# A change to a kernel

A Trainium2 kernel in raw Bass. Each change is traced through the code before it is run; then its result is given, and at the end why.

## The inputs

From the reference program:

~~~python
kernel_name = 'mk_sandwich_d1_jaxref_r8_0d89ff'
~~~

The reference program's inputs, by name, type and shape:

~~~text
L0_attn_x: float32 [16, 256, 128]
L0_attn_w_qkv: float32 [128, 384]
L0_attn_w_out: float32 [128, 128]
L0_attn_b_out: float32 [128]
L0_ffn_ln1_w: float32 [2, 128]
L0_ffn_ln1_b: float32 [2, 128]
L0_ffn_ln2_w: float32 [2, 128]
L0_ffn_ln2_b: float32 [2, 128]
L0_ffn_wq: float32 [2, 128, 128]
L0_ffn_wk: float32 [2, 128, 128]
L0_ffn_wv: float32 [2, 128, 128]
L0_ffn_wo: float32 [2, 128, 128]
L0_ffn_bq: float32 [2, 128]
L0_ffn_bk: float32 [2, 128]
L0_ffn_bv: float32 [2, 128]
L0_ffn_bo: float32 [2, 128]
L0_ffn_gate_w: float32 [2, 128, 8]
L0_ffn_gate_b: float32 [2, 8]
L0_ffn_e_w1: float32 [2, 8, 128, 512]
L0_ffn_e_b1: float32 [2, 8, 512]
L0_ffn_e_w2: float32 [2, 8, 512, 128]
L0_ffn_e_b2: float32 [2, 8, 128]
~~~

## The kernel

This version passes the check below. Parts that the changes do not touch are left out, as marked.

~~~python
from contextlib import ExitStack
import numpy as np
import concourse.bass as bass
from concourse import mybir
ALU = mybir.AluOpType
ACT = mybir.ActivationFunctionType
AX = mybir.AxisListType
F32 = mybir.dt.float32
BF16 = mybir.dt.bfloat16
I32 = mybir.dt.int32
P = 128
H = 16
HD = P // H
HG = 4
NG = H // HG
E = 8
TOP = 2
EPS = 1e-5
SCALE = float(HD) ** -0.5
MASKED = -1e30
TERM = [(0, 0), (0, 1), (0, 2), (1, 0), (1, 1), (2, 0)]
TERMS = len(TERM)
ROWS = TERMS * HD
SHIFT = P - 2
NPRE, NRSTD, NRES, NSPLIT = 4, 4, 14, 3
STACK_DMAS = TERMS
def need(eng, sem, value):
    if isinstance(value, int) and value <= 0:
        return
    eng.wait_ge(sem, value)
def build(nc, x_in, w_qk, w_v, w_o, b_qk, b_v, b_o, ln1, ln2, gate_w, gate_b, e_w1, e_b1, e_w2, e_b2, out):
    B, T, D = x_in.shape
    assert D == P and T == 2 * P and B % 2 == 0 and B >= 8
    L, _, _, DFF = e_w1.shape
    FC = DFF // P
    NT = B * 2
    pe, act, dve, pool, sp = nc.tensor, nc.scalar, nc.vector, nc.gpsimd, nc.sync
    with ExitStack() as ctx:
        def sb(name, shape, dt=F32):
            return ctx.enter_context(nc.sbuf_tensor(name, shape, dt))
        def sem(name):
            return ctx.enter_context(nc.semaphore(name))
        bank = [ctx.enter_context(nc.psum_tensor(f"bank{i}", [P, 512], F32)) for i in range(8)]
        max_bank, exp_bank = bank[0:2], bank[2:4]
        pv_bank, pre_bank, mid_bank, post_bank = bank[4:8]
        x_all = sb("x_all", [P, NT, P])
        f_all = sb("f_all", [P, NT, P])
        hT_all = sb("hT_all", [P, NT * P])
        wqk_s = sb("wqk_s", [P, 3, 2, P])
# ... lines 50 to 52 left out
        bv_s = sb("bv_s", [P, 3, P])
        bo_s = sb("bo_s", [P, 3, P])
        ln1_s = sb("ln1_s", [P, 3, 2])
        ln2_s = sb("ln2_s", [P, L, 2])
        gw_s = sb("gw_s", [P, L, E])
        gb_s = sb("gb_s", [P, L, E])
# ... lines 59 to 62 left out
        ident = sb("ident", [P, P])
# ... lines 64 to 68 left out
        pre_st = sb("pre_st", [P, 2, 6])
        pre_mv = sb("pre_mv", [P, 2, 2, 2])
        pre_r = sb("pre_r", [P, 2, 2])
        xn = sb("xn", [P, 2, 2, P])
        xT = sb("xT", [P, 2, T])
# ... lines 74 to 77 left out
        vaug = sb("vaug", [P, 2, 2, H, 32])
# ... lines 79 to 87 left out
        att = sb("att", [P, 2, 2, P])
        post_st = sb("post_st", [P, 2, 6])
        post_mv = sb("post_mv", [P, 2, 2, 2])
        post_r = sb("post_r", [P, 2, 2])
        st2 = sb("st2", [P, 2, 6])
        mv2 = sb("mv2", [P, 2, 2, 2])
        r2 = sb("r2", [P, 2, 2])
        hn = sb("hn", [P, 2, 2, P])
        hT = sb("hT", [P, 2, T])
        logits = sb("logits", [P, NT, E])
        hmean = sb("hmean", [P, B])
# ... lines 99 to 110 left out
        x_first, x_rest = sem("x_first"), sem("x_rest")
        small_ld = sem("small_ld")
        expert_ld = [sem("expert_ld0"), sem("expert_ld1")]
        pre_stats, pre_rstd, xn_ok = sem("pre_stats"), sem("pre_rstd"), sem("xn_ok")
        xT_ps, xT_sb, qk_ps, v_ps = sem("xT_ps"), sem("xT_sb"), sem("qk_ps"), sem("v_ps")
        qkf_sb, split, v_sb = sem("qkf_sb"), sem("split"), sem("v_sb")
# ... lines 117 to 119 left out
        maxT_ps, mT_sb = sem("maxT_ps"), sem("mT_sb")
        sT_ps, exp_done, sel_done, pv_ps, ot_sb = sem("sT_ps"), sem("exp_done"), sem("sel_done"), sem("pv_ps"), sem("ot_sb")
        o1_ps, attn_n, o2_ps, onT_sb, o3_ps = sem("o1_ps"), sem("attn_n"), sem("o2_ps"), sem("onT_sb"), sem("o3_ps")
        res, post_rstd = sem("res"), sem("post_rstd")
        hT_ps, hT_sb, hT_kept, lg_ps, lg_sb = sem("hT_ps"), sem("hT_sb"), sem("hT_kept"), sem("lg_ps"), sem("lg_sb")
# ... lines 125 to 127 left out
        cw_copied, cwT_ps, cwT_sb, b2_ps, b2_add = sem("cw_copied"), sem("cwT_ps"), sem("cwT_sb"), sem("b2_ps"), sem("b2_add")
        fin_v, fin_p, fin_n, fin_x, out_dma = sem("fin_v"), sem("fin_p"), sem("fin_n"), sem("fin_x"), sem("out_dma")
        SMALL = 12 * 16
# ... lines 131 to 133 left out
            def __init__(self, v, par, phase):
                self.v, self.par, self.phase = v, par, phase
                self.b = v - phase * B
        def item(step, d):
            n, par, phase, lo, hi = step
            if isinstance(n, int):
                v = n + d
                return Item(v, v % 2, v // B) if lo <= v < hi else None
            return Item(n + d, (par + d) % 2, phase)
        def group(step, k, lag):
            d, g = divmod(k - lag, NG)
            return item(step, d), g
        def run_steps(eng, slot, lo, hi):
            def peeled(a, b):
                for n in range(a, b):
                    for k in range(NG):
                        slot((n, n % 2, None, lo, hi), k)
# ... lines 151 to 160 left out
        def alone(eng):
            eng.sem_inc(waited, 1)
        def unit(i, g, u):
            return 12 * i.v + 3 * g + u + 1
        def stack_ready(i):
            return 8 * STACK_DMAS * (i.v + (2 if i.par == 0 else 1))
        def rows_ready(i, g):
            return 32 * i.v + 16 * (g // 2 + 1)
        def pe_max(i, g, u):
            p0 = HG * g
            if g == 0 and u == 0:
                pe.wait_ge(stack_dma[i.par], stack_ready(i))
            need(pe, max_done, unit(i, g, u) - 2)
            bk = max_bank[(g + u) % 2]
            q, k = stack[0:SHIFT, i.par, :, 0], stack[0:SHIFT, i.par, :, 1]
            if u == 0:
                o = bk[:].rearrange("p (h k) -> p h k", h=HG)
                nc.tensor.matmul(o, identb[:], maskneg[:], start=True, stop=False, skip_group_check=True)
                for h in range(HG):
                    m = nc.tensor.matmul(o[:, h], q[:, p0 + h, 0:P], k[:, p0 + h, 0:P],
                                         start=False, stop=True, skip_group_check=True)
            else:
                o = bk[:].rearrange("p (h k) -> p h k", h=2)
                nc.tensor.matmul(o[:, :, P:T], identb[:], maskneg[:, 0:2], start=True, stop=False,
                                 skip_group_check=True)
                for h in range(2):
                    hh = p0 + 2 * (u - 1) + h
                    m = nc.tensor.matmul(o[:, h], q[:, hh, P:T], k[:, hh, :],
                                         start=False, stop=True, skip_group_check=True)
            m.then_inc(max_ps, 1)
# ... lines 191 to 207 left out
        def pe_values(i, g, half):
            G = 4 * i.v + g
            if half == 0:
                need(pe, v_sb, i.v + 1)
                pe.wait_ge(sel_done, 2 * G + 2)
                need(pe, ot_sb, G)
            for h in range(2 * half, 2 * half + 2):
                head = HG * g + h
                o = pv_bank[32 * h:32 * h + 32, 0:T]
                nc.tensor.matmul(o, vaug[:, i.par, 0, head], prob0[:, g % 2, h], start=True, stop=False,
                                 skip_group_check=True)
                m = nc.tensor.matmul(o[:, P:T], vaug[:, i.par, 1, head], prob1[:, g % 2, h],
                                     start=False, stop=True, skip_group_check=True)
            if half == 1:
                m.then_inc(pv_ps, 1)
        def pe_max_T(i, g):
            G = 4 * i.v + g
            pe.wait_ge(negmax, 2 * G + 2)
            need(pe, mT_sb, G)
            o = mid_bank[0:2 * HG, 0:P].bitcast(BF16)
            for qb in range(2):
                m = nc.tensor.transpose(o[:, qb * P:(qb + 1) * P],
                                        mparts[:, g % 2, qb].rearrange("p a h -> p (a h)"), identb[:])
            m.then_inc(maxT_ps, 1)
        def pe_xT(i):
            pe.wait_ge(xn_ok, 2 * i.v + 2)
            need(pe, qkf_sb, 4 * i.v)
            for j in range(2):
                m = nc.tensor.transpose(pre_bank[:, j * P:(j + 1) * P], xn[:, i.par, j], ident[:])
            m.then_inc(xT_ps, 1)
        def pe_qk(i):
            pe.wait_ge(xT_sb, i.v + 1)
            for t in range(2):
                m = nc.tensor.matmul(pre_bank[:, t * T:(t + 1) * T], wqk_s[:, i.phase, t], xT[:, i.par],
                                     start=True, stop=True)
            m.then_inc(qk_ps, 1)
        def pe_v(i):
            need(pe, mT_sb, 4 * i.v - 2)
            for j in range(2):
                m = nc.tensor.matmul(mid_bank[:, j * P:(j + 1) * P], xT[:, i.par, j * P:(j + 1) * P],
                                     wv_s[:, i.phase], start=True, stop=True)
            m.then_inc(v_ps, 1)
        def pe_o1(i, qb):
            if qb == 0:
                pe.wait_ge(ot_sb, 4 * i.v + 4)
                need(pe, res, NRES * (i.v - 1) + 1)
                before = Item(i.v - 1, 1 - i.par, (i.v - 1) // B if isinstance(i.v, int) else i.phase)
                if before.phase > 0:
                    need(pe, hT_sb, before.v - B + 1)
            else:
                pe.wait_ge(attn_n, 4 * i.v + 2)
            for g in range(NG):
                m = nc.tensor.transpose(post_bank[:, g * P:(g + 1) * P], oT[:, i.par, g, qb * P:(qb + 1) * P],
                                        ident[:])
            m.then_inc(o1_ps, 1)
        def pe_o2(i):
            pe.wait_ge(attn_n, 4 * i.v + 4)
            for qb in range(2):
                m = nc.tensor.transpose(post_bank[:, qb * P:(qb + 1) * P], on[:, i.par, qb], ident[:])
            m.then_inc(o2_ps, 1)
        def pe_o3(i):
            pe.wait_ge(onT_sb, i.v + 1)
            for qb in range(2):
                m = nc.tensor.matmul(post_bank[:, qb * P:(qb + 1) * P], onT[:, i.par, qb * P:(qb + 1) * P],
                                     wo_s[:, i.phase], start=True, stop=True)
            m.then_inc(o3_ps, 1)
        def pe_hT(i):
            pe.wait_ge(res, NRES * i.v + NRES)
            for j in range(2):
                m = nc.tensor.transpose(post_bank[:, j * P:(j + 1) * P], hn[:, i.par, j], ident[:])
            m.then_inc(hT_ps, 1)
        def pe_logits(i):
            pe.wait_ge(hT_sb, i.v - B + 1)
            at = 4 * i.v + 11
            pe.wait_ge(mT_sb, min(at, 8 * B) if isinstance(at, int) else at)
            for j in range(2):
                m = nc.tensor.matmul(mid_bank[:, j * E:(j + 1) * E], hT[:, i.par, j * P:(j + 1) * P],
                                     gw_s[:, 0], start=True, stop=True)
            m.then_inc(lg_ps, 1)
        def pe_slot(step, k):
            cur, nxt, nxt2, old, older = (item(step, d) for d in (0, 1, 2, -1, -2))
            (ie, ge), (iv, gv), (im, gm) = group(step, k, 2), group(step, k, 3), group(step, k, 1)
            if cur:
                pe_max(cur, k, 0)
            if ie:
                pe_scores(ie, ge, 0)
            if k == 0 and nxt:
                pe_qk(nxt)
            if k == 3 and old:
                pe_o1(old, 0)
            if im:
                if k == 3 and nxt:
                    pe.wait_ge(v_sb, nxt.v + 1)
                if k == 0 and im.phase == 1:
                    need(pe, lg_sb, im.v - B - 1)
                pe_max_T(im, gm)
            if cur:
                pe_max(cur, k, 1)
            if ie:
                pe_scores(ie, ge, 1)
            if iv:
                pe_values(iv, gv, 0)
            if k == 0 and older:
                pe_o2(older)
            if k == 2 and older and older.phase > 0:
                pe_hT(older)
            if cur:
                pe_max(cur, k, 2)
            if ie:
                pe_scores(ie, ge, 2)
            if iv:
                pe_values(iv, gv, 1)
            if k == 0 and older:
                pe_o3(older)
            if k == 2 and nxt:
                pe_v(nxt)
            if k == 3 and nxt2:
                pe_xT(nxt2)
            if k == 3 and older and older.phase == 1:
                pe_logits(older)
            if k == 3 and old:
                pe_o1(old, 1)
        def act_exp(i, g, u):
            act.wait_ge(sT_ps, unit(i, g, u))
            if u == 0:
                need(act, pv_ps, 4 * i.v + g - 1)
            bk = exp_bank[(g + u) % 2]
            if u == 0:
                o, s = prob1[:, g % 2].rearrange("p h q -> p (h q)"), bk[:]
            else:
                o, s = prob0[:, g % 2, 2 * u - 2:2 * u].rearrange("p h q -> p (h q)"), bk[:]
            nc.scalar.activation(o, s, ACT.Exp, scale=SCALE).then_inc(exp_done, 1)
        def act_oT(i, g):
            act.wait_ge(pv_ps, 4 * i.v + g + 1)
            if g == 0:
                need(act, o1_ps, 2 * (i.v - 2) + 2)
            nc.scalar.copy(oT[:, i.par, g], pv_bank[:, 0:T]).then_inc(ot_sb, 1)
        def act_qk(i, t):
            if t == 0:
                act.wait_ge(qk_ps, i.v + 1)
                need(act, split, NSPLIT * (i.v - 1) + 1)
                need(act, stack_dma[i.par], stack_ready(i) - 16 * STACK_DMAS)
            for o in (qkf[:, t], parts[:, i.par, t, 0]):
                nc.scalar.activation(o, pre_bank[:, t * T:(t + 1) * T], ACT.Identity,
                                     bias=bqk_s[:, i.phase, t:t + 1]).then_inc(qkf_sb, 1)
        def act_part(i):
            act.wait_ge(split, NSPLIT * i.v + 1)
            nc.scalar.copy(parts[:, i.par, :, 1], rest[:]).then_inc(split, 1)
        def act_slot(step, k):
# ... lines 357 to 368 left out
            if k == 0 and older:
                act.wait_ge(o2_ps, older.v + 1)
                need(act, o3_ps, older.v - 1)
                nc.scalar.copy(onT[:, older.par], post_bank[:, 0:T]).then_inc(onT_sb, 1)
            if ie:
                act_exp(ie, ge, 2)
            if k == 0 and nxt:
                act_qk(nxt, 1)
            if k == 3 and nxt2:
                act.wait_ge(xT_ps, nxt2.v + 1)
                need(act, v_ps, nxt2.v - 1)
                nc.scalar.activation(xT[:, nxt2.par], pre_bank[:, 0:T], ACT.Identity,
                                     scale=ln1_s[:, nxt2.phase, 0:1], bias=ln1_s[:, nxt2.phase, 1:2])\
                  .then_inc(xT_sb, 1)
            if k == 2 and older and older.phase > 0:
                act.wait_ge(hT_ps, older.v - B + 1)
                need(act, hT_kept, older.v - B - 1)
                if older.phase == 1:
                    need(act, lg_ps, older.v - B - 1)
                else:
                    need(act, lg_sb, older.v - B - 1)
                nc.scalar.activation(hT[:, older.par], post_bank[:, 0:T], ACT.Identity,
                                     scale=ln2_s[:, older.phase - 1, 0:1], bias=ln2_s[:, older.phase - 1, 1:2])\
                  .then_inc(hT_sb, 1)
        def dve_reduce(i, g, u):
            dve.wait_ge(max_ps, unit(i, g, u))
            if u == 0:
                need(dve, negmax, 2 * (4 * i.v + g) - 2)
            bk = max_bank[(g + u) % 2]
            if u == 0:
                o, s = negm[:, g % 2, 0], bk[:].rearrange("p (h k) -> p h k", h=HG)
            else:
                o, s = negm[:, g % 2, 1, 2 * u - 2:2 * u], bk[:].rearrange("p (h k) -> p h k", h=2)
            nc.vector.tensor_reduce(o, s, AX.X, ALU.max, negate=True).then_inc(max_done, 1)
        def dve_split_max(i, g):
            G = 4 * i.v + g
            dve.wait_ge(max_done, unit(i, g, 2))
            need(dve, maxT_ps, G - 1)
            nc.vector.tensor_copy(mparts[:, g % 2, :, 0], negm[:, g % 2]).then_inc(negmax, 1)
            dve.wait_ge(negmax, 2 * G + 1)
            nc.vector.tensor_tensor(mparts[:, g % 2, :, 1], negm[:, g % 2], mparts[:, g % 2, :, 0],
                                    ALU.subtract).then_inc(negmax, 1)
        def dve_mT(i, g):
            dve.wait_ge(maxT_ps, 4 * i.v + g + 1)
            need(dve, row_dma[g % 2], rows_ready(i, g) - 16)
            nc.vector.tensor_copy(mT[:, g % 2], mid_bank[0:2 * HG, 0:P].bitcast(BF16)).then_inc(mT_sb, 1)
        def dve_norm(i, qb):
            dve.wait_ge(o1_ps, 2 * i.v + qb + 1)
            o = post_bank[:].rearrange("p (h c) -> p h c", c=32)
            need(dve, o2_ps, i.v - 1)
            nc.vector.reciprocal(rden[:, qb], o[:, :, HD]).then_inc(attn_n, 1)
            dve.wait_ge(attn_n, 4 * i.v + 2 * qb + 1)
            nc.vector.tensor_tensor(on[:, i.par, qb].rearrange("p (h d) -> p h d", d=HD), o[:, :, 0:HD],
                                    rden[:, qb].unsqueeze(2).to_broadcast([P, H, HD]),
                                    ALU.mult).then_inc(attn_n, 1)
        def dve_stats(src, st, mv, s, base):
            need(dve, s, base)
            alone(dve)
            for j in range(2):
                nc.vector.bn_stats(st[:, j], src[j]).then_inc(s, 1)
            dve.wait_ge(s, base + 2)
            alone(dve)
            for j in range(2):
                nc.vector.bn_aggr(mv[:, j], st[:, j]).then_inc(s, 1)
        def tiles(t, i):
            return [t[:, bass.ds(2 * i.b + j, 1), :].rearrange("p a d -> p (a d)") for j in range(2)]
        def pair(t, i):
            return t[:, bass.ds(2 * i.b, 2), :]
        def dve_normal(dst, src, mv, r, s, last=1):
            for j in range(2):
                nc.vector.tensor_scalar(dst[j], src[j], mv[:, j, 0:1], r[:, j:j + 1],
                                        ALU.subtract, ALU.mult).then_inc(s, last if j else 1)
        def dve_residual(i):
            base = NRES * i.v
            dve.wait_ge(o3_ps, i.v + 1)
            nc.vector.tensor_tensor(att[:, i.par], post_bank[:, 0:T].rearrange("p (j d) -> p j d", j=2),
                                    bo_s[:, i.phase:i.phase + 1].to_broadcast([P, 2, P]),
                                    ALU.add).then_inc(res, 1)
            dve.wait_ge(res, base + 1)
            if i.phase > 0:
                nc.vector.tensor_tensor(pair(f_all, i), pair(f_all, i), att[:, i.par], ALU.add).then_inc(res, 1)
            src = tiles(f_all, i) if i.phase > 0 else [att[:, i.par, j] for j in range(2)]
            need(dve, post_rstd, NRSTD * (i.v - 2) + 2)
            dve_stats(src, post_st, post_mv[:, i.par], res, base + (2 if i.phase > 0 else 1))
        def dve_after(i):
            base = NRES * i.v
            dve.wait_ge(post_rstd, NRSTD * i.v + (2 if i.phase == 0 else NRSTD))
            if i.phase > 0:
                need(dve, hT_ps, i.v - B - 1)
                dve_normal([hn[:, i.par, j] for j in range(2)], tiles(f_all, i), post_mv[:, i.par],
                           post_r[:, i.par], res, NRES - 7)
                return
            att_j = [att[:, i.par, j] for j in range(2)]
            dve_normal(att_j, att_j, post_mv[:, i.par], post_r[:, i.par], res)
            dve.wait_ge(res, base + 7)
            nc.vector.tensor_tensor(pair(x_all, i), pair(x_all, i), att[:, i.par], ALU.add).then_inc(res, 1)
            need(dve, post_rstd, NRSTD * (i.v - 2) + 4)
            dve_stats(tiles(x_all, i), st2, mv2[:, i.par], res, base + 8)
        def dve_slot(step, k):
            cur, nxt, nxt2, old, older, oldest = (item(step, d) for d in (0, 1, 2, -1, -2, -3))
            im, gm = group(step, k, 1)
            if k == 3 and nxt:
                dve.wait_ge(v_ps, nxt.v + 1)
                need(dve, pv_ps, 4 * (nxt.v - 2) + 4)
                for j in range(2):
                    m = nc.vector.tensor_tensor(
                        vaug[:, nxt.par, j, :, 0:HD],
                        mid_bank[:, j * P:(j + 1) * P].rearrange("p (h d) -> p h d", h=H),
                        bv_s[:, nxt.phase].rearrange("p (h d) -> p h d", h=H), ALU.add)
                m.then_inc(v_sb, 1)
            if k == 0 and oldest and oldest.phase == 1:
                dve.wait_ge(lg_ps, oldest.v - B + 1)
                nc.vector.tensor_tensor(pair(logits, oldest),
                                        mid_bank[:, 0:2 * E].rearrange("p (j e) -> p j e", j=2),
                                        gb_s[:, 0:1].to_broadcast([P, 2, E]), ALU.add).then_inc(lg_sb, 1)
            if k == 0 and older:
                dve_norm(older, 1)
            if k == 3 and older and older.phase == 2:
                dve.wait_ge(hT_sb, older.v - B + 1)
                nc.vector.tensor_reduce(hmean[:, bass.ds(older.b, 1)], hT[:, older.par], AX.X,
                                        ALU.add).then_inc(lg_sb, 1)
            if cur:
                dve_reduce(cur, k, 0)
            if im:
                dve_mT(im, gm)
            if cur:
                dve_reduce(cur, k, 1)
            if k == 2 and older:
                dve_after(older)
            if k == 3 and nxt2:
                dve.wait_ge(pre_rstd, 2 * nxt2.v + 2)
                need(dve, xT_ps, nxt2.v - 1)
                dve_normal([xn[:, nxt2.par, j] for j in range(2)],
                           tiles(x_all if nxt2.phase == 0 else f_all, nxt2), pre_mv[:, nxt2.par],
                           pre_r[:, nxt2.par], xn_ok)
            if k == 1 and older:
                dve_residual(older)
            if k == 3 and old:
                dve_norm(old, 0)
            if cur:
                dve_reduce(cur, k, 2)
                dve_split_max(cur, k)
            if k == 3 and older and older.phase == 0:
                dve.wait_ge(post_rstd, NRSTD * older.v + NRSTD)
                dve_normal(tiles(f_all, older), tiles(x_all, older), mv2[:, older.par], r2[:, older.par], res)
            if k == 1 and nxt2:
                if nxt2.phase == 0:
                    dve.wait_ge(*((x_first, 16) if isinstance(nxt2.v, int) and nxt2.v < 4 else (x_rest, 16)))
                elif nxt2.phase == 1:
                    dve.wait_ge(res, NRES * (nxt2.v - B) + NRES)
                elif isinstance(nxt2.v, int) and nxt2.b == 0:
                    dve.wait_ge(b2_add, B)
                need(dve, pre_rstd, 2 * (nxt2.v - 2) + 2)
                dve_stats(tiles(x_all if nxt2.phase == 0 else f_all, nxt2), pre_st, pre_mv[:, nxt2.par],
                          pre_stats, NPRE * nxt2.v)
        def pool_rstd(mv, r, s, base, last=1):
            alone(pool)
            nc.gpsimd.tensor_scalar(r, mv[:, :, 1], EPS, None, ALU.add).then_inc(s, 1)
            pool.wait_ge(s, base + 1)
            nc.gpsimd.tensor_tensor(r, r, power[:], ALU.pow).then_inc(s, last)
        def pool_select(i, g, u):
            pool.wait_ge(exp_done, unit(i, g, 2 * u))
            alone(pool)
            t = prob1[:, g % 2] if u == 0 else prob0[:, g % 2, :, 0:P]
            nc.gpsimd.affine_select(out=t, in_=t, compare_op=ALU.is_ge, fill=0.0, base=0,
                                    pattern=[[0, HG], [1, P]], channel_multiplier=-1).then_inc(sel_done, 1)
        def pool_rest(i):
            base = NSPLIT * i.v
            pool.wait_ge(qkf_sb, 4 * i.v + 4)
            need(pool, split, base)
            alone(pool)
            nc.gpsimd.tensor_tensor(rest[:], qkf[:], parts[:, i.par, :, 0], ALU.subtract).then_inc(split, 1)
        def pool_part(i):
            pool.wait_ge(split, NSPLIT * i.v + 2)
            alone(pool)
            nc.gpsimd.tensor_tensor(parts[:, i.par, :, 2], rest[:], parts[:, i.par, :, 1],
                                    ALU.subtract).then_inc(split, 1)
        def pool_slot(step, k):
            nxt, nxt2, older = (item(step, d) for d in (1, 2, -2))
            ie, ge = group(step, k, 2)
            if k == 2 and nxt2:
                pool.wait_ge(pre_stats, NPRE * nxt2.v + 4)
                need(pool, xn_ok, 2 * (nxt2.v - 2) + 2)
                pool_rstd(pre_mv[:, nxt2.par], pre_r[:, nxt2.par], pre_rstd, 2 * nxt2.v)
            if k == 2 and older:
                pool.wait_ge(res, NRES * older.v + (5 if older.phase == 0 else 6))
                pool_rstd(post_mv[:, older.par], post_r[:, older.par], post_rstd, NRSTD * older.v,
                          1 if older.phase == 0 else NRSTD - 1)
            if k == 3 and older and older.phase == 0:
                pool.wait_ge(res, NRES * older.v + 12)
                pool_rstd(mv2[:, older.par], r2[:, older.par], post_rstd, NRSTD * older.v + 2)
            if ie:
                pool_select(ie, ge, 0)
                pool_select(ie, ge, 1)
            if k == 0 and nxt:
                pool_rest(nxt)
            if k == 1 and nxt:
                pool_part(nxt)
            if k == 3 and older and older.phase > 0:
                pool.wait_ge(hT_sb, older.v - B + 1)
                nc.gpsimd.tensor_copy(hT_all[:, bass.ds(older.b * T, T)], hT[:, older.par]).then_inc(hT_kept, 1)
        def sp_stack(i):
            sp.wait_ge(split, NSPLIT * i.v + NSPLIT)
            need(sp, sT_ps, 12 * (i.v - 2) + 12)
            alone(sp)
            qk = parts[:, i.par].rearrange("p w a t -> p (w a) t")
            for t, (a, b) in enumerate(TERM):
                sp.dma_start(stack[t * HD:(t + 1) * HD, i.par].rearrange("p h w t -> p (h w) t"),
                             qk[:, a:b + 4:b + 3 - a]).then_inc(stack_dma[i.par], 16)
        def sp_slot(step, k):
            nxt = item(step, 1)
            im, gm = group(step, k, 1)
            if im:
                sp.wait_ge(mT_sb, 4 * im.v + gm + 1)
                alone(sp)
                need(sp, sT_ps, 12 * (im.v - 2) + 3 * gm + 3)
                alone(sp)
                sp.dma_start(stack[SHIFT:P, im.par, HG * gm:HG * (gm + 1), 0],
                             mT[:, gm % 2, :]).then_inc(row_dma[gm % 2], 16)
            if k == 2 and nxt:
                sp_stack(nxt)
        block = ctx.enter_context(nc.Block())
        RUNS = [(0, 2 * B), (2 * B, 3 * B)]
        G0 = 19
        def dve_gate(layer):
            n = [G0 * layer]
            if layer == 0:
                dve.wait_ge(lg_sb, B)
                N, lg = NT, logits[:]
            else:
                N = B
                dve.wait_ge(lg_sb, 2 * B)
                spread = gtmp[:, 0, 0:B]
                nc.vector.tensor_tensor(spread, hmean[:].unsqueeze(2).to_broadcast([P, B, E]),
                                        gw_s[:, 1:2].to_broadcast([P, B, E]), ALU.mult).then_inc(gate_p, 1)
                dve.wait_ge(gate_p, 2)
                lg = logits[:, 0:B]
                nc.vector.scalar_tensor_tensor(out=lg, in0=pre_bank[:, 0:B * E].rearrange("p (b e) -> p b e", e=E),
                                               scalar=1.0 / T, in1=gb_s[:, 1:2].to_broadcast([P, B, E]),
                                               op0=ALU.mult, op1=ALU.add).then_inc(gate_p, 1)
                dve.wait_ge(gate_p, 3)
            def step(ins):
                n[0] += 1
                ins.then_inc(gate_v, 1)
                dve.wait_ge(gate_v, n[0])
            def wide(i):
                return gsm[:, i, 0:N].unsqueeze(2).to_broadcast([P, N, E])
# ... lines 616 to 641 left out
        def act_gate(layer):
            act.wait_ge(gate_v, G0 * layer + 12)
            N = NT if layer == 0 else B
            nc.scalar.activation(gsm[:, 5, 0:N], gsm[:, 4, 0:N], ACT.Exp).then_inc(gate_a, 1)
        def pe_gate():
            pe.wait_ge(gate_p, 1)
            nc.tensor.matmul(pre_bank[:, 0:B * E], ones[:], gtmp[:, 0, 0:B].rearrange("p b e -> p (b e)"),
                             start=True, stop=True).then_inc(gate_p, 1)
        JOBS = (E, TOP)
        def jobs(layer, b):
            return B * E * layer + JOBS[layer] * b
        def pe_hidden(layer, b, e):
            j = jobs(layer, b) + e
            if layer == 1:
                pe.wait_ge(w1_got, j - B * E + 1)
            need(pe, gelu_done, FC * (j - 1))
            for c in range(FC):
                w = (w1_s, w1_job)[layer][:, e, c * P:(c + 1) * P]
                m = nc.tensor.matmul(bank[2 * (e % 2) + c // 2][:, (c % 2) * T:(c % 2 + 1) * T],
                                     w, hT_all[:, bass.ds(b * T, T)], start=True, stop=True)
                if c % 2:
                    m.then_inc(h_ps, 1)
        def pe_output(layer, b, e):
            j = jobs(layer, b) + e
            if layer == 1:
                pe.wait_ge(w2_got, j - B * E + 1)
            pe.wait_ge(gelu_done, FC * j + FC)
            need(pe, acc, 2 * (j - 1))
            for t in range(2):
                for c in range(FC):
                    m = nc.tensor.matmul(bank[4 + e % 2][:, t * P:(t + 1) * P],
                                         hid[:, e % 2, c, t * P:(t + 1) * P], (w2_s, w2_job)[layer][:, e, c],
                                         start=(c == 0), stop=(c == FC - 1))
            m.then_inc(y_ps, 1)
# ... lines 676 to 728 left out
        def dve_expert_w1(b, r):
            e = nc.vector.value_load(chosen[0:1, r, bass.ds(b, 1)], min_val=0, max_val=E - 1)
            need(dve, h_ps, 2 * jobs(1, b - 1) + 2 * r + 2 if not isinstance(b, int) or b > 0 else 0)
            alone(dve)
            nc.vector.tensor_copy(w1_job[:, r:r + 1], w1_s[:, bass.ds(e, 1)]).then_inc(w1_got, 1)
            return e
        def dve_expert_w2(b, r, e):
            need(dve, y_ps, jobs(1, b - 1) + r + 1 if not isinstance(b, int) or b > 0 else 0)
            alone(dve)
            nc.vector.tensor_copy(w2_job[:, r:r + 1], w2_s[:, bass.ds(e, 1)])
            nc.vector.tensor_copy(b1_job[:, r:r + 1], b1_s[:, 1, bass.ds(e, 1)]).then_inc(w2_got, 1)
# ... lines 740 to 742 left out
                def weights(t):
                    at = 2 * b + t if layer == 0 else b
                    return cw[:, bass.ds(at, 1), :].rearrange("p a e -> p (a e)")
# ... lines 746 to 827 left out
            def load_experts(l):
                act.dma_start(w1_s[:], e_w1[l].rearrange("e d f -> d e f")).then_inc(expert_ld[l], 16)
                act.dma_start(w2_s[:].rearrange("p e c d -> p (e c) d"),
                              e_w2[l].rearrange("e (c p) d -> p (e c) d", p=P)).then_inc(expert_ld[l], 16)
# ... lines 832 to 841 left out
        def _(_):
            nc.vector.memset(stack[:, :, :, 1], 1.0).then_inc(vconst_ok, 1)
            nc.vector.memset(vaug[:], 0.0).then_inc(vconst_ok, 1)
            dve.wait_ge(vconst_ok, 2)
            nc.vector.memset(vaug[:, :, :, :, HD:HD + 1], 1.0).then_inc(vconst_ok, 1)
            nc.vector.memset(ones[:], 1.0).then_inc(vconst_ok, 1)
            dve.wait_ge(small_ld, SMALL)
# ... lines 849 to 853 left out
            dve_experts(1)
            dve.wait_ge(b2_add, 2 * B)
            def final(n):
                for par in range(2):
                    i = Item(n + par, par, 0)
                    dve_stats(tiles(f_all, i), st2, mv2[:, par], fin_v, 4 * i.v)
                for par in range(2):
                    i = Item(n + par, par, 0)
                    dve.wait_ge(fin_p, 2 * i.v + 2)
                    dve_normal([hn[:, par, j] for j in range(2)], tiles(f_all, i), mv2[:, par], r2[:, par], fin_n)
                    dve.wait_ge(fin_n, 2 * i.v + 2)
                    nc.vector.tensor_tensor(pair(x_all, i), pair(x_all, i), hn[:, par], ALU.add).then_inc(fin_x, 1)
            with dve.Fori(0, B - 1, 2) as n:
                final(n)
        @block.tensor
        def _(_):
            pe.wait_ge(const_ok, 7)
            pe.wait_ge(vconst_ok, 4)
            pe.wait_ge(small_ld, SMALL)
            run_steps(pe, pe_slot, *RUNS[0])
            pe_experts(0)
            run_steps(pe, pe_slot, *RUNS[1])
            pe_gate()
            pe_experts(1)
def kernel(**inputs):
# ... lines 879 to 884 left out
    def by_feature(w):
        return w.reshape(-1, H, HD).transpose(0, 2, 1).reshape(w.shape)
    def rows(vectors):
        return np.stack(vectors)
    def columns(vectors):
        return np.stack(vectors, axis=-1)
# ... lines 891 to 914 left out
    args = [nc.dram_tensor(k, v.shape, mybir.dt.from_np(v.dtype), kind="ExternalInput").ap()
            for k, v in arrays.items()]
    out = nc.dram_tensor("out", x.shape, F32, kind="ExternalOutput").ap()
# ... lines 918 to 921 left out
~~~

## The check

Each version is built for the chip and then run in the instruction-level simulator with its race detector on. The run must end, and the outputs must be finite and agree with the reference within bounds. A version can fail by a data race, a semaphore race, a deadlock, NaN or inf, wrong values, a read of memory that it has not written, or a refusal by the build. The simulator fills memory that was never written with NaN and refuses most reads of bytes that still belong to an earlier tile.

## Change 1, to the kernel above

~~~diff
--- before.py
+++ after.py
@@ -43,6 +43,7 @@
         bank = [ctx.enter_context(nc.psum_tensor(f"bank{i}", [P, 512], F32)) for i in range(8)]
         max_bank, exp_bank = bank[0:2], bank[2:4]
         pv_bank, pre_bank, mid_bank, post_bank = bank[4:8]
+        v_bank, lg_bank = post_bank[:, 0:T], post_bank[:, T:T + 2 * E]
         x_all = sb("x_all", [P, NT, P])
         f_all = sb("f_all", [P, NT, P])
         hT_all = sb("hT_all", [P, NT * P])
@@ -237,23 +238,21 @@
             m.then_inc(xT_ps, 1)
         def pe_qk(i):
             pe.wait_ge(xT_sb, i.v + 1)
+            if i.v - 4 >= B if isinstance(i.v, int) else i.phase > 0:
+                pe.wait_ge(hT_sb, i.v - 4 - B + 1)
             for t in range(2):
                 m = nc.tensor.matmul(pre_bank[:, t * T:(t + 1) * T], wqk_s[:, i.phase, t], xT[:, i.par],
                                      start=True, stop=True)
             m.then_inc(qk_ps, 1)
         def pe_v(i):
-            need(pe, mT_sb, 4 * i.v - 2)
             for j in range(2):
-                m = nc.tensor.matmul(mid_bank[:, j * P:(j + 1) * P], xT[:, i.par, j * P:(j + 1) * P],
+                m = nc.tensor.matmul(v_bank[:, j * P:(j + 1) * P], xT[:, i.par, j * P:(j + 1) * P],
                                      wv_s[:, i.phase], start=True, stop=True)
             m.then_inc(v_ps, 1)
         def pe_o1(i, qb):
             if qb == 0:
                 pe.wait_ge(ot_sb, 4 * i.v + 4)
                 need(pe, res, NRES * (i.v - 1) + 1)
-                before = Item(i.v - 1, 1 - i.par, (i.v - 1) // B if isinstance(i.v, int) else i.phase)
-                if before.phase > 0:
-                    need(pe, hT_sb, before.v - B + 1)
             else:
                 pe.wait_ge(attn_n, 4 * i.v + 2)
             for g in range(NG):
@@ -273,19 +272,19 @@
             m.then_inc(o3_ps, 1)
         def pe_hT(i):
             pe.wait_ge(res, NRES * i.v + NRES)
+            end = (2 if i.v < 2 * B else 3) * B if isinstance(i.v, int) else None
+            pe.wait_ge(qkf_sb, 4 * (min(i.v + 4, end) if end else i.v + 4))
             for j in range(2):
-                m = nc.tensor.transpose(post_bank[:, j * P:(j + 1) * P], hn[:, i.par, j], ident[:])
+                m = nc.tensor.transpose(pre_bank[:, T + j * P:T + (j + 1) * P], hn[:, i.par, j], ident[:])
             m.then_inc(hT_ps, 1)
         def pe_logits(i):
             pe.wait_ge(hT_sb, i.v - B + 1)
-            at = 4 * i.v + 11
-            pe.wait_ge(mT_sb, min(at, 8 * B) if isinstance(at, int) else at)
             for j in range(2):
-                m = nc.tensor.matmul(mid_bank[:, j * E:(j + 1) * E], hT[:, i.par, j * P:(j + 1) * P],
+                m = nc.tensor.matmul(lg_bank[:, j * E:(j + 1) * E], hT[:, i.par, j * P:(j + 1) * P],
                                      gw_s[:, 0], start=True, stop=True)
             m.then_inc(lg_ps, 1)
         def pe_slot(step, k):
-            cur, nxt, nxt2, old, older = (item(step, d) for d in (0, 1, 2, -1, -2))
+            cur, nxt, nxt2, old, older, oldest = (item(step, d) for d in (0, 1, 2, -1, -2, -3))
             (ie, ge), (iv, gv), (im, gm) = group(step, k, 2), group(step, k, 3), group(step, k, 1)
             if cur:
                 pe_max(cur, k, 0)
@@ -294,12 +293,12 @@
             if k == 0 and nxt:
                 pe_qk(nxt)
             if k == 3 and old:
+                if nxt:
+                    pe.wait_ge(v_sb, nxt.v + 1)
+                if oldest and oldest.phase == 1:
+                    pe.wait_ge(lg_sb, oldest.v - B + 1)
                 pe_o1(old, 0)
             if im:
-                if k == 3 and nxt:
-                    pe.wait_ge(v_sb, nxt.v + 1)
-                if k == 0 and im.phase == 1:
-                    need(pe, lg_sb, im.v - B - 1)
                 pe_max_T(im, gm)
             if cur:
                 pe_max(cur, k, 1)
@@ -309,7 +308,7 @@
                 pe_values(iv, gv, 0)
             if k == 0 and older:
                 pe_o2(older)
-            if k == 2 and older and older.phase > 0:
+            if k == 3 and older and older.phase > 0:
                 pe_hT(older)
             if cur:
                 pe_max(cur, k, 2)
@@ -319,12 +318,16 @@
                 pe_values(iv, gv, 1)
             if k == 0 and older:
                 pe_o3(older)
-            if k == 2 and nxt:
+            if k == 1 and older and (nxt or oldest and oldest.phase == 1):
+                pe.wait_ge(res, NRES * older.v + 1)
+            if k == 1 and oldest and oldest.phase == 1:
+                pe_logits(oldest)
+            if k == 1 and nxt:
                 pe_v(nxt)
+            if k == 3 and older and older.phase > 0 and nxt2:
+                pe.wait_ge(hT_sb, older.v - B + 1)
             if k == 3 and nxt2:
                 pe_xT(nxt2)
-            if k == 3 and older and older.phase == 1:
-                pe_logits(older)
             if k == 3 and old:
                 pe_o1(old, 1)
         def act_exp(i, g, u):
@@ -374,22 +377,22 @@
                 act_exp(ie, ge, 2)
             if k == 0 and nxt:
                 act_qk(nxt, 1)
+            if k == 3 and older and older.phase > 0:
+                act.wait_ge(hT_ps, older.v - B + 1)
+                need(act, hT_kept, older.v - B - 1)
+                if older.phase == 1:
+                    need(act, lg_ps, older.v - B - 1)
+                else:
+                    need(act, lg_sb, older.v - B - 1)
+                nc.scalar.activation(hT[:, older.par], pre_bank[:, T:2 * T], ACT.Identity,
+                                     scale=ln2_s[:, older.phase - 1, 0:1], bias=ln2_s[:, older.phase - 1, 1:2])\
+                  .then_inc(hT_sb, 1)
             if k == 3 and nxt2:
                 act.wait_ge(xT_ps, nxt2.v + 1)
                 need(act, v_ps, nxt2.v - 1)
                 nc.scalar.activation(xT[:, nxt2.par], pre_bank[:, 0:T], ACT.Identity,
                                      scale=ln1_s[:, nxt2.phase, 0:1], bias=ln1_s[:, nxt2.phase, 1:2])\
                   .then_inc(xT_sb, 1)
-            if k == 2 and older and older.phase > 0:
-                act.wait_ge(hT_ps, older.v - B + 1)
-                need(act, hT_kept, older.v - B - 1)
-                if older.phase == 1:
-                    need(act, lg_ps, older.v - B - 1)
-                else:
-                    need(act, lg_sb, older.v - B - 1)
-                nc.scalar.activation(hT[:, older.par], post_bank[:, 0:T], ACT.Identity,
-                                     scale=ln2_s[:, older.phase - 1, 0:1], bias=ln2_s[:, older.phase - 1, 1:2])\
-                  .then_inc(hT_sb, 1)
         def dve_reduce(i, g, u):
             dve.wait_ge(max_ps, unit(i, g, u))
             if u == 0:
@@ -421,11 +424,12 @@
             nc.vector.tensor_tensor(on[:, i.par, qb].rearrange("p (h d) -> p h d", d=HD), o[:, :, 0:HD],
                                     rden[:, qb].unsqueeze(2).to_broadcast([P, H, HD]),
                                     ALU.mult).then_inc(attn_n, 1)
-        def dve_stats(src, st, mv, s, base):
+        def dve_stats(src, st, s, base):
             need(dve, s, base)
             alone(dve)
             for j in range(2):
                 nc.vector.bn_stats(st[:, j], src[j]).then_inc(s, 1)
+        def dve_moments(st, mv, s, base):
             dve.wait_ge(s, base + 2)
             alone(dve)
             for j in range(2):
@@ -444,83 +448,104 @@
             nc.vector.tensor_tensor(att[:, i.par], post_bank[:, 0:T].rearrange("p (j d) -> p j d", j=2),
                                     bo_s[:, i.phase:i.phase + 1].to_broadcast([P, 2, P]),
                                     ALU.add).then_inc(res, 1)
-            dve.wait_ge(res, base + 1)
             if i.phase > 0:
+                dve.wait_ge(res, base + 1)
                 nc.vector.tensor_tensor(pair(f_all, i), pair(f_all, i), att[:, i.par], ALU.add).then_inc(res, 1)
+        def summed(i):
+            return NRES * i.v + (2 if i.phase > 0 else 1)
+        def dve_residual_stats(i):
             src = tiles(f_all, i) if i.phase > 0 else [att[:, i.par, j] for j in range(2)]
+            dve_stats(src, post_st, res, summed(i))
+        def dve_residual_moments(i):
             need(dve, post_rstd, NRSTD * (i.v - 2) + 2)
-            dve_stats(src, post_st, post_mv[:, i.par], res, base + (2 if i.phase > 0 else 1))
-        def dve_after(i):
-            base = NRES * i.v
+            dve_moments(post_st, post_mv[:, i.par], res, summed(i))
+        def dve_normalise(i):
             dve.wait_ge(post_rstd, NRSTD * i.v + (2 if i.phase == 0 else NRSTD))
             if i.phase > 0:
                 need(dve, hT_ps, i.v - B - 1)
                 dve_normal([hn[:, i.par, j] for j in range(2)], tiles(f_all, i), post_mv[:, i.par],
                            post_r[:, i.par], res, NRES - 7)
-                return
-            att_j = [att[:, i.par, j] for j in range(2)]
-            dve_normal(att_j, att_j, post_mv[:, i.par], post_r[:, i.par], res)
-            dve.wait_ge(res, base + 7)
+            else:
+                att_j = [att[:, i.par, j] for j in range(2)]
+                dve_normal(att_j, att_j, post_mv[:, i.par], post_r[:, i.par], res)
+        def dve_x(i):
+            dve.wait_ge(res, NRES * i.v + 7)
             nc.vector.tensor_tensor(pair(x_all, i), pair(x_all, i), att[:, i.par], ALU.add).then_inc(res, 1)
-            need(dve, post_rstd, NRSTD * (i.v - 2) + 4)
-            dve_stats(tiles(x_all, i), st2, mv2[:, i.par], res, base + 8)
+        def dve_f(i):
+            dve.wait_ge(post_rstd, NRSTD * i.v + NRSTD)
+            dve_normal(tiles(f_all, i), tiles(x_all, i), mv2[:, i.par], r2[:, i.par], res)
+        def dve_values(i):
+            dve.wait_ge(v_ps, i.v + 1)
+            need(dve, pv_ps, 4 * (i.v - 2) + 4)
+            for j in range(2):
+                m = nc.vector.tensor_tensor(vaug[:, i.par, j, :, 0:HD],
+                                            v_bank[:, j * P:(j + 1) * P].rearrange("p (h d) -> p h d", h=H),
+                                            bv_s[:, i.phase].rearrange("p (h d) -> p h d", h=H), ALU.add)
+            m.then_inc(v_sb, 1)
+        def dve_logits(i):
+            dve.wait_ge(lg_ps, i.v - B + 1)
+            nc.vector.tensor_tensor(pair(logits, i), lg_bank.rearrange("p (j e) -> p j e", j=2),
+                                    gb_s[:, 0:1].to_broadcast([P, 2, E]), ALU.add).then_inc(lg_sb, 1)
+        def dve_mean(i):
+            dve.wait_ge(hT_sb, i.v - B + 1)
+            nc.vector.tensor_reduce(hmean[:, bass.ds(i.b, 1)], hT[:, i.par], AX.X, ALU.add).then_inc(lg_sb, 1)
+        def dve_input(i):
+            if i.phase == 0:
+                dve.wait_ge(*((x_first, 16) if isinstance(i.v, int) and i.v < 4 else (x_rest, 16)))
+            elif i.phase == 1:
+                dve.wait_ge(res, NRES * (i.v - B) + NRES)
+            elif isinstance(i.v, int) and i.b == 0:
+                dve.wait_ge(b2_add, B)
+            return tiles(x_all if i.phase == 0 else f_all, i)
         def dve_slot(step, k):
             cur, nxt, nxt2, old, older, oldest = (item(step, d) for d in (0, 1, 2, -1, -2, -3))
             im, gm = group(step, k, 1)
-            if k == 3 and nxt:
-                dve.wait_ge(v_ps, nxt.v + 1)
-                need(dve, pv_ps, 4 * (nxt.v - 2) + 4)
-                for j in range(2):
-                    m = nc.vector.tensor_tensor(
-                        vaug[:, nxt.par, j, :, 0:HD],
-                        mid_bank[:, j * P:(j + 1) * P].rearrange("p (h d) -> p h d", h=H),
-                        bv_s[:, nxt.phase].rearrange("p (h d) -> p h d", h=H), ALU.add)
-                m.then_inc(v_sb, 1)
-            if k == 0 and oldest and oldest.phase == 1:
-                dve.wait_ge(lg_ps, oldest.v - B + 1)
-                nc.vector.tensor_tensor(pair(logits, oldest),
-                                        mid_bank[:, 0:2 * E].rearrange("p (j e) -> p j e", j=2),
-                                        gb_s[:, 0:1].to_broadcast([P, 2, E]), ALU.add).then_inc(lg_sb, 1)
-            if k == 0 and older:
-                dve_norm(older, 1)
-            if k == 3 and older and older.phase == 2:
-                dve.wait_ge(hT_sb, older.v - B + 1)
-                nc.vector.tensor_reduce(hmean[:, bass.ds(older.b, 1)], hT[:, older.par], AX.X,
-                                        ALU.add).then_inc(lg_sb, 1)
             if cur:
                 dve_reduce(cur, k, 0)
             if im:
                 dve_mT(im, gm)
-            if cur:
-                dve_reduce(cur, k, 1)
-            if k == 2 and older:
-                dve_after(older)
+            if k == 0 and older:
+                dve_norm(older, 1)
+            if k == 1 and older:
+                dve_residual(older)
+            if k == 2 and nxt2:
+                need(dve, pre_rstd, 2 * (nxt2.v - 2) + 2)
+                dve_moments(pre_st, pre_mv[:, nxt2.par], pre_stats, NPRE * nxt2.v)
             if k == 3 and nxt2:
                 dve.wait_ge(pre_rstd, 2 * nxt2.v + 2)
                 need(dve, xT_ps, nxt2.v - 1)
-                dve_normal([xn[:, nxt2.par, j] for j in range(2)],
-                           tiles(x_all if nxt2.phase == 0 else f_all, nxt2), pre_mv[:, nxt2.par],
-                           pre_r[:, nxt2.par], xn_ok)
+                dve_normal([xn[:, nxt2.par, j] for j in range(2)], tiles(x_all if nxt2.phase == 0 else f_all, nxt2),
+                           pre_mv[:, nxt2.par], pre_r[:, nxt2.par], xn_ok)
+            if cur:
+                dve_reduce(cur, k, 1)
             if k == 1 and older:
-                dve_residual(older)
+                dve_residual_stats(older)
+            if k == 2 and older:
+                dve_normalise(older)
+            if k == 3 and older and older.phase == 0:
+                dve_stats(tiles(x_all, older), st2, res, NRES * older.v + 8)
             if k == 3 and old:
                 dve_norm(old, 0)
+            if k == 0 and oldest and oldest.phase == 2:
+                dve_mean(oldest)
             if cur:
                 dve_reduce(cur, k, 2)
                 dve_split_max(cur, k)
+            if k == 0 and oldest and oldest.phase == 0:
+                dve_f(oldest)
+            if k == 2 and nxt:
+                dve_values(nxt)
+            if k == 2 and oldest and oldest.phase == 1:
+                dve_logits(oldest)
+            if k == 1 and older:
+                dve_residual_moments(older)
+            if k == 1 and nxt2:
+                dve_stats(dve_input(nxt2), pre_st, pre_stats, NPRE * nxt2.v)
+            if k == 2 and older and older.phase == 0:
+                dve_x(older)
             if k == 3 and older and older.phase == 0:
-                dve.wait_ge(post_rstd, NRSTD * older.v + NRSTD)
-                dve_normal(tiles(f_all, older), tiles(x_all, older), mv2[:, older.par], r2[:, older.par], res)
-            if k == 1 and nxt2:
-                if nxt2.phase == 0:
-                    dve.wait_ge(*((x_first, 16) if isinstance(nxt2.v, int) and nxt2.v < 4 else (x_rest, 16)))
-                elif nxt2.phase == 1:
-                    dve.wait_ge(res, NRES * (nxt2.v - B) + NRES)
-                elif isinstance(nxt2.v, int) and nxt2.b == 0:
-                    dve.wait_ge(b2_add, B)
-                need(dve, pre_rstd, 2 * (nxt2.v - 2) + 2)
-                dve_stats(tiles(x_all if nxt2.phase == 0 else f_all, nxt2), pre_st, pre_mv[:, nxt2.par],
-                          pre_stats, NPRE * nxt2.v)
+                need(dve, post_rstd, NRSTD * (older.v - 2) + 4)
+                dve_moments(st2, mv2[:, older.par], res, NRES * older.v + 8)
         def pool_rstd(mv, r, s, base, last=1):
             alone(pool)
             nc.gpsimd.tensor_scalar(r, mv[:, :, 1], EPS, None, ALU.add).then_inc(s, 1)
@@ -544,29 +569,30 @@
             nc.gpsimd.tensor_tensor(parts[:, i.par, :, 2], rest[:], parts[:, i.par, :, 1],
                                     ALU.subtract).then_inc(split, 1)
         def pool_slot(step, k):
-            nxt, nxt2, older = (item(step, d) for d in (1, 2, -2))
+            nxt, nxt2, older, oldest = (item(step, d) for d in (1, 2, -2, -3))
             ie, ge = group(step, k, 2)
+            if k == 2 and older:
+                pool.wait_ge(res, summed(older) + 4)
+                pool_rstd(post_mv[:, older.par], post_r[:, older.par], post_rstd, NRSTD * older.v,
+                          1 if older.phase == 0 else NRSTD - 1)
+            if k == 0 and oldest and oldest.phase == 0:
+                pool.wait_ge(res, NRES * oldest.v + 12)
+                pool_rstd(mv2[:, oldest.par], r2[:, oldest.par], post_rstd, NRSTD * oldest.v + 2)
+            if ie:
+                pool_select(ie, ge, 0)
             if k == 2 and nxt2:
                 pool.wait_ge(pre_stats, NPRE * nxt2.v + 4)
                 need(pool, xn_ok, 2 * (nxt2.v - 2) + 2)
                 pool_rstd(pre_mv[:, nxt2.par], pre_r[:, nxt2.par], pre_rstd, 2 * nxt2.v)
-            if k == 2 and older:
-                pool.wait_ge(res, NRES * older.v + (5 if older.phase == 0 else 6))
-                pool_rstd(post_mv[:, older.par], post_r[:, older.par], post_rstd, NRSTD * older.v,
-                          1 if older.phase == 0 else NRSTD - 1)
-            if k == 3 and older and older.phase == 0:
-                pool.wait_ge(res, NRES * older.v + 12)
-                pool_rstd(mv2[:, older.par], r2[:, older.par], post_rstd, NRSTD * older.v + 2)
             if ie:
-                pool_select(ie, ge, 0)
                 pool_select(ie, ge, 1)
             if k == 0 and nxt:
                 pool_rest(nxt)
             if k == 1 and nxt:
                 pool_part(nxt)
-            if k == 3 and older and older.phase > 0:
-                pool.wait_ge(hT_sb, older.v - B + 1)
-                nc.gpsimd.tensor_copy(hT_all[:, bass.ds(older.b * T, T)], hT[:, older.par]).then_inc(hT_kept, 1)
+            if k == 0 and oldest and oldest.phase > 0:
+                pool.wait_ge(hT_sb, oldest.v - B + 1)
+                nc.gpsimd.tensor_copy(hT_all[:, bass.ds(oldest.b * T, T)], hT[:, oldest.par]).then_inc(hT_kept, 1)
         def sp_stack(i):
             sp.wait_ge(split, NSPLIT * i.v + NSPLIT)
             need(sp, sT_ps, 12 * (i.v - 2) + 12)
@@ -856,7 +882,8 @@
             def final(n):
                 for par in range(2):
                     i = Item(n + par, par, 0)
-                    dve_stats(tiles(f_all, i), st2, mv2[:, par], fin_v, 4 * i.v)
+                    dve_stats(tiles(f_all, i), st2, fin_v, 4 * i.v)
+                    dve_moments(st2, mv2[:, par], fin_v, 4 * i.v)
                 for par in range(2):
                     i = Item(n + par, par, 0)
                     dve.wait_ge(fin_p, 2 * i.v + 2)
~~~

### Trace

1. The hunks in order.
- `v_bank`/`lg_bank` become views of `post_bank`: columns 0:256 and 256:272.
- `pe_qk` gains a `hT_sb` wait; `pe_v` loses `mT_sb` and writes `v_bank`; `pe_o1` loses its `hT_sb` wait.
- `pe_hT` writes `pre_bank[:, T:2T]` with a `qkf_sb` wait; `pe_logits` writes `lg_bank` and loses `mT_sb`.
- `pe_slot`: hT moves to k=3, logits to `oldest` k=1, v to k=1; the `v_sb` and `lg_sb` waits move before `pe_o1(old, 0)`.
- `act_slot`: the hT activation moves to k=3 ahead of xT.
- `dve_stats` splits into stats and moments; `dve_slot` is reordered; `dve_f`, `dve_mean`, `dve_logits` serve `oldest`.
- `pool_slot` is reordered; the r2 work and the hT copy serve `oldest` at k=0. `final` calls both halves.

2. Steps around the runs. run_steps is partly left out. The passing DVE code already used `oldest` for phase 1, and `dve_gate` waits `lg_sb` at B, so item 2B-1 needs step 2B+2 at k=0; `peeled` runs all four k. Whether the dynamic loop for phase 0 starts with n-3 in range is not printed. Phase 1 needed that already, and `B >= 8` with a parity step of 2 is compatible with it. No finding is based on this.

3. Counts on `res`. Phase 0: residual 1, stats 3, moments 5, normalise 7, `dve_x` 8, stats 10, moments 12, `dve_f` 14. Phase 1 and 2: 1, 2, 4, 6, then 1+7 gives 14. Does item v start before item v-1 has all 14? `dve_f` of v-1 is in step v+2, k=0; `dve_residual(v)` is in step v+2, k=1, later on the same queue. The pool waits `summed+4` (5 or 6) and 12, which match. `post_rstd`: the second pair of v-1 is at step v+2, k=0, before the pair of v at k=2. The numbering holds.

4. Statistics buffers. `pre_st` is written at k=1 and aggregated at k=2; its next write is a step later. `post_st` is written and aggregated inside k=1, and `st2` inside k=3. Each aggregate waits `base + 2`. `pre_mv` has `need(dve, pre_rstd, 2 * (nxt2.v - 2) + 2)`. `final` passes the same bases. Closed by those waits and by `need(dve, s, base)` at the head of `dve_stats`, ahead of each rewrite.

5. `pre_bank`. In step n, k=3, `pe_hT(n-2)` waits `qkf_sb` at 4(n+2): ACT has read q and k for items through n+1. For the tail the value is capped at 4·2B or 4·3B. PE then waits `hT_sb` before `pe_xT(nxt2)`, so ACT's read of the upper half does not meet that write. When `nxt2` is None the wait is absent: can `pe_hT(n-1)` overwrite item n-2 early? In phase 1, `pe_logits(n-2)` in step n+1, k=1 waits `hT_sb` first. In phase 2, `dve_mean(n-2)` waits `hT_sb` at k=0, and PE waits for the later normalise through `res`. Both tails are ordered. `pe_qk(n+1)` waits `hT_sb` for item n-3, which is the last one transposed.

6. `v_bank` at the start. `pe_v(0)` is in step -1, k=1, its read `dve_values(0)` in step -1, k=2. `pe_v(1)` is in step 0, k=1, with `older` None, so no `res` wait. Is it ordered after the read? `pe_max(0, 0, 2)` waits `max_done` ≥ 3-2 = 1, and that increment is `dve_reduce(0, 0, 0)`, issued after `dve_values(0)`. The Trainium skill gives VectorE a strict FIFO queue and a pipeline that empties before the next operation starts, so the PSUM read is over. Step 2B behaves the same way with 2B as the item.

7. `post_bank` in the middle, say v=B+5, n=B+5, all neighbours present. k=0: norm, o2, onT, o3 on item B+3. k=1: PE waits `res` at 14(B+3)+1, so the residual has read the bank; then logits(B+2), v(B+6). k=2: DVE reads both regions. k=3: PE waits `v_sb` B+7 and `lg_sb` 3, then o1(B+4). Everything is ordered.

8. Deadlock. PE's k=3 `v_sb` and `lg_sb` waits look back to DVE work at k=2; that DVE work waits on v and logits from k=1. ACT's hT comes after `act_exp(ie, ge, 2)`, whose scores PE issues before waiting `hT_sb`. ACT's `lg_ps` need at v-B-1 concerns logits of the previous step. Pool's k=0 wait for `res` 12 concerns the previous step's end. act_slot is partly left out, but the printed order has no cycle.

9. The tail of phase 1, hi = 2B. Step 2B: `old` = 2B-1, `oldest` = 2B-3, so the `lg_sb` wait is executed at k=3, for item 2B-3. Step 2B+1: `old` = 2B is None, `older` = 2B-1, `oldest` = 2B-2.
- PE k=1: waits `res` 14(2B-1)+1, then `pe_logits(2B-2)` writes `lg_bank`.
- DVE k=2: `dve_normalise(2B-1)` brings `res` to 14·2B; later in the same slot `dve_logits(2B-2)` reads `lg_bank` and increments `lg_sb` to B-1.
- PE k=3: the block `if k == 3 and old:` is skipped, and the `lg_sb` wait with it. `pe_hT(2B-1)` waits `res` 14·2B, which the normalise already supplied.
- Step 2B+2, k=1: `older` is None, so no `res` wait; `pe_logits(2B-1)` waits only `hT_sb` at B and writes the same `lg_bank`.

10. Is there another path from `dve_logits(2B-2)` to that write? ACT's hT(2B-1) waits `hT_ps`, `hT_kept` at B-2, and `lg_ps` at B-2, none supplied by that DVE instruction. PE's `cur`, `ie`, `iv` and `im` are all None from step 2B+1 on, so there is no `max_done`, `negmax` or `mT_sb` wait. The `res` value predates the read, and DVE increments `res` no more. Before the change, `if k == 0 and im.phase == 1` held an `lg_sb` wait and logits sat in `mid_bank`. In the old tail, DVE read logits(2B-2) at step 2B+1, k=0, before the normalise that released `pe_hT(2B-1)`. That implicit order is now reversed, because the read follows the normalise.

11. What the race means. The write is a `start=True` matmul into the very columns DVE reads, on the same PSUM bank. The Trainium skill says that a PE write against a VectorE read in one bank and quadrant must be guarded by a semaphore. Usual timing (normalise, PE, ACT, PE) probably puts the read first, so values may come out right, but no edge orders the two.

12. Experts after the run. pe_experts is partly left out. `pe_logits(2B-1)` waited `hT_sb` B, which clears `pre_bank`; `dve_gate` follows `lg_sb` B. In run 1, `xn_ok` follows `b2_add` B before `pe_v(2B)`. Nothing further is seen.

13. Weighing. Numbering, slots and bank handovers hold in the steady state and at the starts. The one printed gap is the missing edge between `dve_logits(2B-2)` and `pe_logits(2B-1)` at the end of run 0. It exists on every schedule as an unordered pair, so a race detector is expected to report it. A hidden barrier in run_steps would close it. Forecast: a data race.

Verdict before the run: it fails with a data race (chance of passing: 24 in 100).

### Result

The version failed with a data race.

~~~text
PsumBankConflict: PSUM bank conflict (core 0): PE WRITE(bank7) and the earlier DVE READ(bank7) both use PSUM bank 7, partitions 0-31, and nothing orders them: the earlier instruction is DVE instruction #1523 and engine PE is only synchronized with DVE instructions through #1522.
Prior Instruction I-6894 : DVE TensorTensor wait:S[lg_ps]>=15 out=[dt.float32@logits_set+224:[[256, 128], [1, 16]]] in=[dt.float32@bank7_set+256:[[512, 128], [1, 16]], dt.float32@gb_s_set:[[16, 128], [0, 2], [1, 8]]] op=AluOpType.add  update:S[lg_sb]++1
Current Instruction I-12267 :  PE Matmult wait:S[hT_sb]>=16 out=[dt.float32@bank7_set+256:[[512, 128], [1, 8]]] in=[dt.float32@gw_s_set:[[16, 128], [1, 8]], dt.float32@hT_set+256:[[512, 128], [1, 128]]] start_tensor_calc=True stop_tensor_calc=True tile_size=(128, 128) tile_position=(0, 0) 
~~~

## Trying a fix

Steps 9 and 10 found this. DVE #1523 (I-6894, `lg_ps` >= 15) is `dve_logits(2B-2)`, and PE I-12267 (`hT_sb` >= 16) is `pe_logits(2B-1)`, with B = 16. PE reaches only #1522. `pe_logits` must wait for the preceding logits read.

~~~diff
--- before.py
+++ after.py
@@ -280,4 +280,5 @@
         def pe_logits(i):
             pe.wait_ge(hT_sb, i.v - B + 1)
+            need(pe, lg_sb, i.v - B)
             for j in range(2):
                 m = nc.tensor.matmul(lg_bank[:, j * E:(j + 1) * E], hT[:, i.par, j * P:(j + 1) * P],
~~~

For item 2B-1 the new wait asks `lg_sb` for B-1, which `dve_logits(2B-2)` supplies in the preceding step without needing the blocked matmul. In the steady state it repeats the count already awaited before `pe_o1(old, 0)`, so it adds no cycle. Item B asks for zero. The remaining risk is a second fault in the moved tails or behind left-out lines, though the printed handovers of both banks look ordered. Chance of passing: 87 in 100.

The patched version passed the check.

The run confirms that one `lg_sb` wait in `pe_logits` removes the conflict in the simulator; the patched version was not run on a chip. The patch cures the fault. It orders only the next logits write after the preceding read, repeats a count already awaited in the steady state, and gives up no part of the change.

## Why change 1 failed

The deciding rule, in the Trainium skill and the message, is that PE and VectorE accesses to one PSUM bank and quadrant must be ordered. If they overlap, a chip reports `PSUM_COLLISION` and may return wrong data. Whether these two overlap on a chip was not run.

In the original kernel, DVE read the earlier logits at k=0, before the `dve_after` whose `res` released `pe_hT`.

The trace in hindsight. The forecast was right. Steps 9 and 10 decided it and hold: they followed the tail, where `old` is None, and found that the `res` value predates the read. Step 6 leans on the Vector pipeline emptying, which the Trainium skill limits to instructions that are held. Steps 2, 8 and 12 touch left-out parts of run_steps, act_slot and pe_experts. The patched version passed with one added wait, so the simulator found no further fault there. Step 11's usual timing is a guess, not run.

To carry over. When a PSUM handover wait is placed under a pipeline-neighbour condition such as `old`, walk the drain steps where that neighbour is None. Check that the next write is still ordered after the read, for example by a wait on the read's own count or through another count that a later compute instruction of the reading engine raises.
